# GRU layer, expert-choice routed feed-forward, and residual add to the output

A Trainium2 kernel in raw Bass, and a series of changes to it. Each change is traced through the code, then its result is given.

The kernel steps a GRU over `T` steps, with the tensor engine forming gate sums in PSUM, the scalar engine doing presets and tanh, and the vector engine forming the new state, which stays on chip in `tok` as the `NT` = 32 blocks that `tile(n)` returns. Router scores are then searched for each expert's threshold in rounds of counting, while the tensor engine multiplies the tiles by the expert weights in PSUM banks that `bank(n)`, from tile 12 on, takes from a ring of `BANKS = 6`. The scalar engine presets each bank with the expert bias (`ffn_preset`) and copies tiles 12 to 20 back to `tok` between and after the rounds (`ffn_stored`); tiles 21 to 31 stay in PSUM until the vector engine reads them (`ffn_done`). The final vector loop follows `OUT_ORDER`, scales each tile by its routing weight, adds the reloaded input `xs_tile(n)` and raises `out_ready`. The sync and scalar queues store alternate tiles, and `stored` counts the completed stores.

## The inputs

The reference program's inputs, by name, type and shape:

~~~text
x: float32 [16, 256, 512]
cond_2048: float32 [16, 512]
L0_cond_W_ih: float32 [512, 1536]
L0_cond_W_hh: float32 [512, 1536]
L0_cond_b_ih: float32 [1536]
L0_cond_b_hh: float32 [1536]
L0_ffn_router_w: float32 [512, 16]
L0_ffn_router_b: float32 [16]
L0_ffn_expert_w: float32 [512, 512]
L0_ffn_expert_b: float32 [512]
~~~

## The kernel

This version passes the check below. Parts that the changes do not touch are left out, as marked.

~~~python
import concourse.bass as bass
from concourse import mybir
from contextlib import ExitStack
def gru_expert_choice_kernel(nc, x, cond, w_ih, w_hh, b_ih, b_hh, router_w, router_b, expert_w, expert_b, out):
    F32, F16, BF16, U16 = mybir.dt.float32, mybir.dt.float16, mybir.dt.bfloat16, mybir.dt.uint16
    ALU = mybir.AluOpType
    ACT = mybir.ActivationFunctionType
    AX = mybir.AxisListType
    B, T, D = x.shape
    NE = router_w.shape[1]
    P = 128
    Q = 32
    J = P // Q
    K = D // P
    KH = K // 2
    G = 3
    S = Q // B
    TT = P // B
    NT = T // TT
    NB = T // S
    CAP = (B * T) // NE
    NG = 4
    NI = P // NE
    QUAD = 4
    SEG = B * NG
    HC = KH * Q
    IN, R_, Z_, HN = 0, HC, 2 * HC, 3 * HC
    GC = 4 * HC
    PAIRS = 3
    GROUP = 2 * S
    GROUPS = T // GROUP
    UPPER_ROUNDS, LOWER_ROUNDS = 14 // 2, 16 // 2
    XS = 16
    SOFT_AT, EXP_AT = [4, 5, 6, 12, 13, 14, 15], 7
    PAD = P
    IN_LOOP = 12
    UNITS = K * 4
    FIRST = 18
    PORTIONS = [4, 3, 3, 3, 3]
    TURN = GROUP * len(PORTIONS)
    BANKS = 6
    LAST_UNITS, SOFTMAX_UNITS, ROUND_UNITS, SHORT_UNITS = [3, 6, 6, 6], 20, 10, 4
    EVACUATED = 9
    IN_PSUM = IN_LOOP + EVACUATED
    PSUM_PLACES = [0, 1, 2, 3, 4, 9, 14, 18, 22, 27, 31]
    stored_tiles, psum_tiles = iter(range(IN_PSUM)), iter(range(IN_PSUM, NT))
    OUT_ORDER = [next(psum_tiles if i in PSUM_PLACES else stored_tiles) for i in range(NT)]
    FFN_LOADS = (3 + NI + K) * 16
    X_DMAS = J * S * 16
    x_blocks = x.rearrange("b (n r j) (k i c) -> n i r b (j k) c", j=J, r=S, k=K, i=J)
    x_rows = x.rearrange("b (n t) d -> n b t d", t=TT)
    out_rows = out.rearrange("b (n t) d -> n b t d", t=TT)
    ctx = ExitStack()
    with ctx:
        def sb(name, shape, dt=F32):
            return ctx.enter_context(nc.sbuf_tensor(name, shape, dt))
        def pb(name, shape):
            return ctx.enter_context(nc.psum_tensor(name, shape, F32))
        def sem(name):
            return ctx.enter_context(nc.semaphore(name))
        whh = sb("whh", [P, K, G, D])
        wih = sb("wih", [P, K, 1 + G, D])
        we = sb("we", [P, K, D])
# ... lines 64 to 85 left out
        new_n = [sb(f"new_n{a}", [P, KH, B]) for a in range(2)]
        def tile(n):
            return tok[:, PAD + n * D:PAD + (n + 1) * D]
        x_first = tile(NT - 2)
        h0 = tile(NT - 3)[0:B, :]
        h0_t = tile(NT - 1)[:, 0:K * B]
        ident = tile(NT - 4)[:, 0:P]
        ones = tile(NT - 4)[0:1, P:P + Q]
        bih, bhh = (tok[0:1, PAD + n * D:PAD + (n + G) * D].rearrange("p (g c) -> p g c", g=G) for n in (NT - 8, NT - 12))
        xs = sb("xs", [P, XS, D])
        def xs_tile(n):
            late = n - XS
            if late < 0:
                return xs[:, n, :]
            if late < K * G:
                return whh[:, late // G, late % G, :]
            return w_sums[:, :, :, :, :].rearrange("p s k g c -> p (s k g c)")[:, (late - K * G) * D:(late - K * G + 1) * D]
        free = [wih[:, c // G, c % G, :] for c in range(G * K)]
        chosen, above, tie, prefix, rank = (free[c] for c in range(5))
        lower = free[7].bitcast(U16)[:, 0:D]
        junk = [free[9].bitcast(U16)[:, 0:D], free[10].bitcast(U16)[:, 0:D], free[11].bitcast(U16)[:, 0:D]]
        scores_by_expert = sb("scores_by_expert", [P, D])
        Sc = scores_by_expert[:, :]
        upper_bits = sb("upper_bits", [P, D], U16)
        upper = upper_bits[:, :]
        by_token_scores = sb("by_token_scores", [P, P])
        scores = by_token_scores[:, :].rearrange("p (n e) -> p n e", e=NE)
        same_expert = sb("same_expert", [P, P], F16)
        before = sb("before", [P, P], F16)
        group_of = sb("group_of", [P, NI])
        row = sb("row", [P, P // NE])
        row_inv = sb("row_inv", [P, P // NE])
        thr_upper = sb("thr_upper", [P, 1])
        thr_lower = sb("thr_lower", [P, 1])
        thr = sb("thr", [P, 1])
        target = sb("target", [P, 3])
# ... lines 122 to 129 left out
        R = sb("R", [P, SEG], F16)
# ... lines 131 to 142 left out
        weight_ps = gates[1][1][:, 2 * SEG:2 * SEG + NG * NI]
        def bank(n):
            return ffn_ps if n < IN_LOOP else ffn_ring[(n - IN_LOOP) % BANKS]
        wih_loaded = [sem(f"wih_loaded{kc}") for kc in range(K)]
# ... lines 147 to 182 left out
        p7_done = sem("p7_done")
        p7_taken = sem("p7_taken")
        p7_added = sem("p7_added")
        gh_done = [sem(f"gh_done{a}") for a in range(2)]
        th_ready = [sem(f"th_ready{a}") for a in range(2)]
        u_ready = [sem(f"u_ready{a}") for a in range(2)]
        v_ready = [sem(f"v_ready{a}") for a in range(2)]
        n_ready = [sem(f"n_ready{a}") for a in range(2)]
        zT_ready = [sem(f"zT_ready{a}") for a in range(2)]
        nT_ready = [sem(f"nT_ready{a}") for a in range(2)]
        new_n_ready = [sem(f"new_n_ready{a}") for a in range(2)]
        h_ready = [sem(f"h_ready{a}") for a in range(2)]
        half_h_ready = sem("half_h_ready")
        ffn_preset = sem("ffn_preset")
        ffn_done = sem("ffn_done")
        ffn_stored = sem("ffn_stored")
        log_done = sem("log_done")
        soft = sem("soft")
        log_taken = sem("log_taken")
        soft_exp = sem("soft_exp")
        shifted = sem("shifted")
        cand_ready = sem("cand_ready")
        cnt_own = sem("cnt_own")
        cnt_all = sem("cnt_all")
        thr_moved = sem("thr_moved")
        thr_turned = sem("thr_turned")
        key_ready = sem("key_ready")
        cnt_act = sem("cnt_act")
        reached_ready = sem("reached_ready")
        R_ready = sem("R_ready")
        R_summed = sem("R_summed")
        chosen_ready = sem("chosen_ready")
        weight_done = sem("weight_done")
        xs_loaded = [sem(f"xs_loaded{p}") for p in range(4)]
        out_ready = sem("out_ready")
        stored = sem("stored")
        ctx.enter_context(nc.allow_low_precision(reason="whole numbers of at most D, exact in float16"))
        block = ctx.enter_context(nc.Block())
        @block.sync
        def _(sp):
            def load_x(n):
                for i in range(J):
                    for r in range(S):
                        rows = slice(Q * i + B * r, Q * i + B * (r + 1))
                        sp.dma_start(x_in[rows, n % 2, :].rearrange("p (jk c) -> p jk c", c=Q),
                                     x_blocks[n, i, r]).then_inc(x_loaded[n % 2], 16)
            sp.dma_start(x_first, x_rows[0]).then_inc(first_loaded, 16)
            for kc in range(K):
                sp.dma_start(wih[:, kc, 1:, :].rearrange("p g d -> p (g d)"),
                             w_ih[kc * P:(kc + 1) * P, :]).then_inc(wih_loaded[kc], 16)
            for kc in range(K):
                sp.dma_start(whh[:, kc, :, :].rearrange("p g d -> p (g d)"),
                             w_hh[kc * P:(kc + 1) * P, :]).then_inc(whh_loaded[kc], 16)
            sp.wait_ge(whh_loaded[K - 1], 16)
            load_x(1)
            sp.wait_ge(start_zeroed, 2)
            for hi in range(2):
                sp.dma_start(wr[:, hi, :, hi * NE:(hi + 1) * NE],
                             router_w.rearrange("(k p) e -> p k e", p=P)).then_inc(ffn_w_loaded, 16)
            for i in range(NI):
                sp.dma_start(br[i * NE:(i + 1) * NE, :],
                             router_b.rearrange("(e o) -> e o", o=1)).then_inc(ffn_w_loaded, 16)
            sp.dma_start(be[:, :], expert_b.partition_broadcast(P)).then_inc(ffn_w_loaded, 16)
            def load_xs(n):
                sp.dma_start(xs_tile(n), x_rows[n]).then_inc(xs_loaded[n // 8], 16)
            for n in range(2, NT):
                if n >= 3:
                    sp.wait_ge(xT_ready, (n - 1) * K)
                load_x(n)
                if n == 2:
                    for k in range(K):
                        sp.wait_ge(h_ready[1], 4 + k)
                        sp.dma_start(we[:, k, :], expert_w[k * P:(k + 1) * P, :]).then_inc(ffn_w_loaded, 16)
                if n - 2 < XS:
                    load_xs(n - 2)
            sp.wait_ge(gh_done[1], T)
            for n in range(XS, NT):
                if n > XS:
                    sp.wait_ge(cnt_all, n - XS)
                load_xs(n)
            for i in range(0, NT, 2):
                sp.wait_ge(out_ready, i + 1)
                sp.dma_start(out_rows[OUT_ORDER[i]], tile(OUT_ORDER[i])).then_inc(stored, 16)
            sp.wait_ge(stored, NT * 16)
        @block.gpsimd
        def _(pool):
            step = 0
            def then_step(ins):
                nonlocal step
                step += 1
                ins.then_inc(masks_step, 1)
                pool.wait_ge(masks_step, step)
            def fill(out_, columns, p):
                return nc.gpsimd.affine_select(out=out_, in_=out_, pattern=[*[[0, c] for c in columns], [-1, NE]],
                                               compare_op=ALU.not_equal, fill=1.0, base=-p, channel_multiplier=1)
            nc.gpsimd.memset(ones, 1.0).then_inc(ones_ready, 1)
            then_step(nc.gpsimd.memset(ident, 0.0))
            nc.gpsimd.affine_select(out=ident, in_=ident, pattern=[[-1, P]], compare_op=ALU.not_equal, fill=1.0, base=0,
                                    channel_multiplier=1).then_inc(ident_ready, 1)
            nc.gpsimd.memset(tok[:, 0:PAD], 0.0).then_inc(pad_cleared, 1)
            then_step(nc.gpsimd.memset(same_expert[:, :], 0.0))
            then_step(nc.gpsimd.memset(before[:, :], 0.0))
            then_step(nc.gpsimd.memset(group_of[:, :], 1.0))
            for i in range(NI):
                then_step(fill(same_expert[:, :], [NI], NE * i))
            by_group = before[:, :].rearrange("p (j h e) -> p j h e", j=J, h=2)
            for j in range(J):
                for hi in range(2):
                    p = Q * j + NE * hi
                    if j + 1 < J:
                        then_step(fill(by_group[:, j + 1:, hi, :], [J - 1 - j], p))
                    if hi == 0:
                        then_step(fill(by_group[:, :, 1, :], [J], p))
            then_step(nc.gpsimd.affine_select(out=group_of[:, :], in_=group_of[:, :], pattern=[[-NE, NI]],
                                              compare_op=ALU.is_ge, fill=0.0, base=0, channel_multiplier=1))
            nc.gpsimd.affine_select(out=group_of[:, :], in_=group_of[:, :], pattern=[[NE, NI]], compare_op=ALU.is_ge,
                                    fill=0.0, base=NE - 1, channel_multiplier=-1).then_inc(masks_ready, 1)
        @block.scalar
        def _(act):
            act.dma_start(bih[:, 0, :], b_ih.rearrange("(o g c) -> o g c", o=1, g=G)[:, 2]).then_inc(b_loaded, 16)
            act.dma_start(bih[:, 1:, :], b_ih.rearrange("(o g c) -> o g c", o=1, g=G)[:, 0:2]).then_inc(b_loaded, 16)
            act.dma_start(bhh, b_hh.rearrange("(o g c) -> o g c", o=1, g=G)).then_inc(b_loaded, 16)
            act.dma_start(h0, cond).then_inc(h0_loaded, 16)
            act.wait_ge(start_zeroed, 1)
            nc.scalar.activation(warm[:, 1:2], warm[:, 0:1], ACT.Tanh)
            def preset_bank(ps, a):
                return nc.scalar.activation(ps[:, 0:GC], bias[:, a, :], ACT.Copy)
            def preset_hn(ps, a):
                return nc.scalar.activation(ps[:, HN:GC], bias[:, a, HN:GC], ACT.Copy)
            def begin_group(g):
                preset_hn(gates[2 * g % PAIRS][1], 1)
                preset_bank(gates[2 * g % PAIRS][0], 0).then_inc(first_preset, 1)
            def copy_p1(g):
                act.wait_ge(p1_done, g)
                first, second = gates[2 * g % PAIRS]
                nc.scalar.activation(second[:, IN:HN], first[:, IN:HN], ACT.Copy).then_inc(p1_copied, 1)
            def copy_p6(g):
                third, fourth = gates[(2 * g + 1) % PAIRS]
                if g == 1:
                    act.wait_ge(bias_turned, 1)
                preset_bank(fourth, 1).then_inc(fourth_preset, 1)
                preset_hn(third, 0)
                act.wait_ge(p6_done, g)
                nc.scalar.activation(third[:, IN:HN], gates[2 * g % PAIRS][1][:, IN:HN], ACT.Copy).then_inc(p6_copied, 1)
            def take_p5(g):
                act.wait_ge(p5_done, g)
                nc.scalar.activation(p5[:, :], gates[(2 * g + 1) % PAIRS][1][:, IN:HN], ACT.Copy).then_inc(p5_taken, 1)
            def take_p7(g):
                act.wait_ge(p7_done, g)
                nc.scalar.activation(p7[:, :], gates[(2 * g + 1) % PAIRS][0][:, IN:HN], ACT.Copy).then_inc(p7_taken, 1)
            def tanh_rz(t, a):
                act.wait_ge(gh_done[a], t + 1)
                nc.scalar.activation(th[a][:, :, :].rearrange("p g c -> p (g c)"), gates[t // S % PAIRS][a][:, R_:HN], ACT.Tanh,
                                     scale=0.5).then_inc(th_ready[a], 1)
            def tanh_n(t, a):
                act.wait_ge(v_ready[a], t + 1)
                nc.scalar.activation(n_t[a][:, :], v[a][:, :], ACT.Tanh).then_inc(n_ready[a], 1)
            def preset_ffn(n):
                earlier = [m for m in range(min(n, IN_PSUM)) if bank(m) is bank(n)]
                if earlier:
                    act.wait_ge(ffn_stored, earlier[-1] + 1)
                nc.scalar.activation(bank(n)[:, :], be[:, :], ACT.Copy).then_inc(ffn_preset, 1)
            def store_ffn(n):
                act.wait_ge(ffn_done, n + 1)
                act.wait_ge(log_done, n // QUAD + 1)
                nc.scalar.activation(tile(n), bank(n)[:, :], ACT.Copy).then_inc(ffn_stored, 1)
            def exp_scores(g):
                act.wait_ge(shifted, g + 1)
                nc.scalar.activation(scores, scores, ACT.Exp).then_inc(soft_exp, 1)
            act.wait_ge(bias_summed, 1)
            for a in range(2):
                nc.scalar.activation(bias[:, a, :], gates[0][a][:, 0:GC], ACT.Copy).then_inc(bias_ready, 1)
            act.wait_ge(bias_ready, 2)
            for a in range(2):
                preset_bank(gates[1][a], a).then_inc(preset[a], 1)
            act.wait_ge(h0_ready, 1)
            begin_group(1)
            for t in range(T):
# ... lines 361 to 377 left out
                if t == FIRST - GROUP:
                    act.wait_ge(ffn_w_loaded, FFN_LOADS)
                    preset_ffn(0)
                n, portion = divmod(t - FIRST + GROUP, TURN)
# ... lines 382 to 394 left out
            def count_third(r, key):
                act.wait_ge(cand_ready, r)
                nc.scalar.activation(junk[2], key, ACT.Sign, bias=cand[:, 2:3],
                                     accum_out=cnt[:, 2:3]).then_inc(cnt_act, 1)
            for r in range(1, UPPER_ROUNDS + LOWER_ROUNDS + 1):
                if r == 1 or r == UPPER_ROUNDS + 1:
                    act.wait_ge(key_ready, NG if r == 1 else NG + 1)
                count_third(r, upper if r <= UPPER_ROUNDS else lower)
                if r % 2:
                    store_ffn(IN_LOOP + r // 2)
                else:
                    preset_ffn(IN_LOOP + BANKS + r // 2 - 1)
            preset_ffn(IN_LOOP + EVACUATED + BANKS - 2)
            store_ffn(IN_PSUM - 1)
            preset_ffn(IN_PSUM + BANKS - 1)
            for i in range(NT):
                if OUT_ORDER[i] >= IN_PSUM and OUT_ORDER[i] + BANKS < NT:
                    act.wait_ge(out_ready, i + 1)
                    preset_ffn(OUT_ORDER[i] + BANKS)
                if i % 2:
                    act.wait_ge(out_ready, i + 1)
                    act.dma_start(out_rows[OUT_ORDER[i]], tile(OUT_ORDER[i])).then_inc(stored, 16)
        @block.tensor
        def _(pe):
            def by_tile(w, kc, a):
                return w[:, kc, 0:G, a * HC * J:(a + 1) * HC * J].rearrange("p g (k j c) -> p j g k c", j=J, c=Q)
            def project(q, a, kc):
                for j in range(J):
                    mm = nc.tensor.matmul(gates[q][a][Q * j:Q * (j + 1), IN:HN].rearrange("b (g k c) -> b g k c", g=G, k=KH),
                                          xT[:, 0, kc, Q * q:Q * (q + 1)], by_tile(wih, kc, a)[:, j],
                                          start=False, stop=(kc == K - 1), skip_group_check=True)
                return mm
            def product(ps, rows, columns):
                for k in range(KH):
                    for j in range(J):
                        mm = nc.tensor.matmul(ps[Q * j:Q * (j + 1), IN:HN].rearrange("b (g k c) -> b g k c", g=G, k=KH),
                                              rows(k), columns(k, j), start=False, stop=(k == KH - 1), skip_group_check=True)
                return mm
            def part(half, a):
                return lambda k, j: by_tile(wih, half * KH + k, a)[:, j]
            def t3(k, j):
                return wih[:, 0:G, G, k * HC * J:(k + 1) * HC * J].rearrange("p g (k j c) -> p j g k c", j=J, c=Q)[:, j]
            def w_sum(i):
                return lambda k, j: w_sums[:, i, k, :, :].rearrange("p g (k j c) -> p j g k c", j=J, c=Q)[:, j]
            def x_part(g, block, half):
                n, first = g // 2, (g % 2 * 2 + block) * Q
                return lambda k: xT[:, n % 2, half * KH + k, first:first + Q]
            def x_sum(g, i):
                return lambda k: xS[:, g // 2 % 2, i - 1, k, g % 2, :]
# ... lines 444 to 472 left out
            def recurrent(t, a, kc):
# ... lines 474 to 484 left out
                if kc == K - 1:
                    mm.then_inc(gh_done[a], 1)
            def step(t):
                if t:
# ... lines 489 to 495 left out
                            recurrent(t, a, kc)
                    return
                for kc in range(KH):
                    recurrent(t, 0, kc)
                if t % S == 1:
                    pe.wait_ge(v_ready[1], t)
                recurrent(t, 1, 0)
                pe.wait_ge(h_ready[1], t)
                for kc in range(KH, K):
                    recurrent(t, 0, kc)
                for kc in range(1, K):
                    recurrent(t, 1, kc)
            unit = 0
            def expert(units, widest=1):
                nonlocal unit
                last = min(unit + units, NT * UNITS)
                while unit < last:
                    n, kc, quarter = unit // UNITS, unit % UNITS // 4, unit % 4
                    width = widest if quarter == 0 and unit + widest <= last else 1
                    unit += width
                    cols = slice(quarter * P, (quarter + width) * P)
                    if kc == 0 and quarter == 0:
                        pe.wait_ge(ffn_preset, n + 1)
                    for j in range(J):
                        mm = nc.tensor.matmul(bank(n)[Q * j:Q * (j + 1), cols], tile(n)[:, kc * P + Q * j:kc * P + Q * (j + 1)],
                                              we[:, kc, cols], start=False, stop=(kc == K - 1), skip_group_check=True)
                    if kc == K - 1 and quarter + width == 4:
                        mm.then_inc(ffn_done, 1)
            def router(quad):
                g, hi = quad // 2, quad % 2
                if hi == 0 and g:
                    pe.wait_ge(log_taken, g)
                for kc in range(K):
                    if quad == NT // QUAD - 1 and kc % KH == 0:
                        pe.wait_ge(h_ready[kc // KH], T)
                    for j in range(J):
                        mm = nc.tensor.matmul(log_ps[Q * j:Q * (j + 1), g, :], wr[:, hi, kc, :],
                                              tile(quad * QUAD + j)[:, kc * P:(kc + 1) * P],
                                              start=False, stop=(kc == K - 1), skip_group_check=True)
                mm.then_inc(log_done, 1)
            def set_bits(ps):
                for j in range(J):
                    mm = nc.tensor.matmul(ps[Q * j:Q * (j + 1), :], zeros16[:, 0:Q], zeros16[:, :], start=True, stop=True,
                                          skip_group_check=True)
                return mm
# ... lines 541 to 546 left out
            for k in range(K):
                mm = nc.tensor.matmul(ffn_ps[:, k * P:(k + 1) * P], x_first[:, k * P:(k + 1) * P], ident,
                                      start=False, stop=True, skip_group_check=True)
            mm.then_inc(x_first_turned, 1)
            pe.wait_ge(h0_loaded, 16)
            for k in range(K):
                mm = nc.tensor.matmul(gates[2][0][:, k * B:(k + 1) * B], h0[:, k * P:(k + 1) * P], ident[0:B, 0:B],
                                      start=False, stop=True, skip_group_check=True)
            mm.then_inc(h0_turned, 1)
            pe.wait_ge(ones_ready, 1)
            pe.wait_ge(b_loaded, 3 * 16)
            for a in range(2):
                for b, first in ((bih, IN), (bhh, R_)):
                    for j in range(J):
                        mm = nc.tensor.matmul(gates[0][a][Q * j:Q * (j + 1), first:first + G * HC]
                                              .rearrange("b (g k c) -> b g k c", g=G, k=KH), ones,
                                              b[:, :, a * HC * J:(a + 1) * HC * J].rearrange("p g (k j c) -> p j g k c", j=J, c=Q)[:, j],
                                              start=False, stop=(b is bhh), skip_group_check=True)
            mm.then_inc(bias_summed, 1)
            pe.wait_ge(xT_ready, K)
            for q in range(2):
                for a in range(2):
                    pe.wait_ge(bias_ready if q == 0 else preset[a], a + 1 if q == 0 else 1)
                for kc in range(K):
                    pe.wait_ge(wih_turned, kc + 1)
                    for a in range(2):
                        mm = project(q, a, kc)
                    if q == 1 and kc == KH - 1:
                        mm.then_inc(plain_used, 1)
            pe.wait_ge(pad_cleared, 1)
            for t in range(T):
# ... lines 578 to 592 left out
            def sum_counts(own, third=None):
                if third is not None:
                    pe.wait_ge(cnt_act, third)
                pe.wait_ge(cnt_own, own)
                c = 1 if third is None else 3
                nc.tensor.matmul(cnt_ps[:, 0:c], same_expert[:, :], cnt[:, 0:c],
                                 start=True, stop=True).then_inc(cnt_all, 1)
            pe.wait_ge(masks_ready, 1)
            for r in range(1, UPPER_ROUNDS + 1):
# ... lines 602 to 605 left out
            for r in range(UPPER_ROUNDS + 2, UPPER_ROUNDS + LOWER_ROUNDS + 2):
                sum_counts(r, r - 1)
                expert(ROUND_UNITS if r < UPPER_ROUNDS + LOWER_ROUNDS + 1 else SHORT_UNITS)
            sum_counts(UPPER_ROUNDS + LOWER_ROUNDS + 2)
            expert(SHORT_UNITS)
            pe.wait_ge(R_ready, 1)
            nc.tensor.matmul(R_total_ps, same_expert[:, :], R[:, :], start=True, stop=True)
            nc.tensor.matmul(R_before_ps, before[:, :], R[:, :], start=True, stop=True).then_inc(R_summed, 1)
            expert(ROUND_UNITS + SHORT_UNITS)
            for g in range(NG):
                pe.wait_ge(chosen_ready, g + 1)
                mm = nc.tensor.matmul(weight_ps[:, g * NI:(g + 1) * NI], chosen[:, g * P:(g + 1) * P],
                                      group_of[:, :], start=True, stop=True, skip_group_check=True)
            mm.then_inc(weight_done, 1)
            expert(NT * UNITS, widest=4)
        @block.vector
        def _(dve):
            V = nc.vector
            V.memset(zeros16[:, :], 0.0).then_inc(zeros16_ready, 1)
            V.memset(warm[:, :], 0.0).then_inc(start_zeroed, 1)
            V.memset(wr[:, :, :, :], 0.0).then_inc(start_zeroed, 1)
            V.memset(zeros[:, :], 0.0)
            def turn_x(n, k):
                if k == 0:
                    dve.wait_ge(x_loaded[n % 2], (n + 1) // 2 * X_DMAS)
                V.transpose(xT[:, n % 2, k, :].rearrange("p (r j b) -> p j r b", r=S, j=J),
                            x_in[:, n % 2, :].rearrange("p (j k c) -> p k j c", j=J, k=K)[:, k]).then_inc(xT_ready, 1)
            def sum_x(n, i):
                by_part = xT[:, n % 2, :, :].rearrange("p (half k) (g block q) -> p half block k g q", half=2, g=2, block=2)
                a11, a21, a12, a22 = (by_part[:, half, block] for half in range(2) for block in range(2))
                s1, s2 = (xS[:, n % 2, c] for c in range(2))
                in0, in1, op = {1: (a21, a22, ALU.add), 2: (s1, a11, ALU.subtract), 3: (a11, a21, ALU.subtract),
                                4: (a12, s2, ALU.subtract)}[i]
                if i == 1:
                    dve.wait_ge(xT_ready, (n + 1) * K)
                if i == 2 or i == 4:
                    dve.wait_ge(xS_ready, n * 4 + i // 2)
                V.tensor_tensor(xS[:, n % 2, i - 1], in0, in1, op).then_inc(xS_ready, 1)
            def add_p5(g):
                dve.wait_ge(p5_taken, g)
                second = gates[2 * g % PAIRS][1]
                V.tensor_tensor(second[:, IN:HN], second[:, IN:HN], p5[:, :], ALU.add).then_inc(p5_added, 1)
            def add_p7(g):
                dve.wait_ge(p7_taken, g)
                fourth = gates[(2 * g + 1) % PAIRS][1]
                V.tensor_tensor(fourth[:, IN:HN], fourth[:, IN:HN], p7[:, :], ALU.add).then_inc(p7_added, 1)
            dve.wait_ge(x_first_turned, 1)
            for k in range(K):
# ... lines 654 to 657 left out
            dve.wait_ge(h0_ready, 1)
            V.tensor_scalar(half_h[:, :, :], h0_t.rearrange("p (k b) -> p k b", k=K), 0.5, None, ALU.mult).then_inc(half_h_ready, 1)
            for kc in range(K):
                dve.wait_ge(wih_loaded[kc], 16)
                V.tensor_copy(wih[:, kc, 0, :], wih[:, kc, G, :]).then_inc(wih_turned, 1)
            for i in range(1, 5):
                sum_x(0, i)
# ... lines 665 to 669 left out
            dve.wait_ge(w_summed, 1)
            V.tensor_tensor(w_sums[:, 0], T3, b11, ALU.add).then_inc(w_summed, 1)
            dve.wait_ge(w_summed, 2)
            V.tensor_tensor(w_sums[:, 1], b21, w_sums[:, 0], ALU.subtract).then_inc(w_summed, 1)
# ... lines 674 to 679 left out
            def step(t):
# ... lines 681 to 685 left out
                def take_r(a):
                    dve.wait_ge(th_ready[a], t + 1)
                    V.scalar_tensor_tensor(u[a][:, :], th[a][:, 0, :], 1.0, ps[a][:, HN:GC], ALU.add, ALU.mult).then_inc(u_ready[a], 1)
                def add_in(a):
                    dve.wait_ge(u_ready[a], t + 1)
                    V.scalar_tensor_tensor(v[a][:, :], u[a][:, :], 0.5, ps[a][:, IN:R_], ALU.mult, ALU.add).then_inc(v_ready[a], 1)
                def turn_z(a):
                    V.transpose(zT[a][:, :, :].rearrange("p k q -> p (k q)"), th[a][:, 1, :]).then_inc(zT_ready[a], 1)
                def take_z(a):
                    dve.wait_ge(zT_ready[a], t + 1)
                    dve.wait_ge(half_h_ready, t + 1)
                    V.scalar_tensor_tensor(z_h[a][:, :, :], zT[a][:, :, rows], 1.0, half_h[:, chunks[a], :], ALU.add, ALU.mult)
                def turn_n(a):
                    dve.wait_ge(n_ready[a], t + 1)
                    V.transpose(nT[a][:, :, :].rearrange("p k q -> p (k q)"), n_t[a][:, :]).then_inc(nT_ready[a], 1)
                def take_n(a):
                    dve.wait_ge(nT_ready[a], t + 1)
                    V.scalar_tensor_tensor(new_n[a][:, :, :], zT[a][:, :, rows], 1.0, nT[a][:, :, rows],
                                           ALU.subtract, ALU.mult).then_inc(new_n_ready[a], 1)
                def new_state(a):
                    dve.wait_ge(new_n_ready[a], t + 1)
                    V.scalar_tensor_tensor(by_chunk[:, chunks[a]], new_n[a][:, :, :], -0.5, z_h[a][:, :, :],
                                           ALU.mult, ALU.add).then_inc(h_ready[a], 1)
# ... lines 709 to 726 left out
            def mark(ins):
                nonlocal chain
                chain += 1
                ins.then_inc(soft, 1)
                return chain
            def link(ins):
                mark(ins)
                dve.wait_ge(soft, chain)
            def soften(g, i):
                cols = slice(g * P, (g + 1) * P)
                def by_row(of):
                    return of[:, :].unsqueeze(2).broadcast_to([P, P // NE, NE])
# ... lines 739 to 759 left out
            def start_search(thr_part, rounds):
                V.memset(thr_part[:, :], 0.0)
                for c in range(3):
                    unit = float(1 << 2 * rounds - 2)
                    V.memset(steps[:, 0, c:c + 1], (unit, 2 * unit, -3 * unit)[c])
                    V.memset(steps[:, 0, 3 + c:4 + c], (unit, unit, -unit)[c])
                    last = V.memset(cand[:, c:c + 1], (unit, 2 * unit, 0.5 - 3 * unit)[c])
                last.then_inc(cand_ready, 1)
# ... lines 768 to 796 left out
            def count(key):
                for c in range(2):
                    last = V.tensor_scalar(junk[c], key, cand[:, c:c + 1], None, ALU.is_ge, ALU.add,
                                           accum_out=cnt[:, c:c + 1])
                last.then_inc(cnt_own, 1)
            def prepare(thr_part, new, moved):
                V.tensor_scalar(thr_away[:, :], thr_part[:, :], -1.0, 0.5, ALU.mult, ALU.add).then_inc(thr_turned, 1)
                V.tensor_scalar(steps[:, 1 - new, :], steps[:, new, :], 0.25, None, ALU.mult)
                V.scalar_tensor_tensor(base[:, 0:2], steps[:, new, 0:2], 0.25, thr_part[:, :].broadcast_to([P, 2]),
                                       ALU.mult, ALU.add)
                dve.wait_ge(thr_turned, moved + 1)
                V.scalar_tensor_tensor(base[:, 2:3], steps[:, new, 2:3], 0.25, thr_away[:, :], ALU.mult, ALU.add)
            def reach(r, moved):
                dve.wait_ge(cnt_all, r)
                V.scalar_tensor_tensor(reached[:, :], cnt_ps[:, 0:3], 1.0, target[:, :], ALU.mult, ALU.is_ge,
                                       accum_out=n_reached[:, :]).then_inc(reached_ready, 1)
                dve.wait_ge(reached_ready, moved + 1)
            def move(out_, thr_part, last_steps):
                V.scalar_tensor_tensor(out_, steps[:, last_steps, 3:4], n_reached[:, :], thr_part[:, :],
                                       ALU.mult, ALU.add).then_inc(thr_moved, 1)
            def refine(r, moved, thr_part, key, new, turned):
                reach(r, moved)
                V.scalar_tensor_tensor(cand[:, :], steps[:, 1 - new, 3:6], n_reached[:, :],
                                       base[:, :], ALU.mult, ALU.add).then_inc(cand_ready, 1)
                move(thr_part[:, :], thr_part, 1 - new)
                dve.wait_ge(cand_ready, moved + 2)
                count(key)
                dve.wait_ge(thr_moved, moved + 1)
                prepare(thr_part, new, turned)
# ... lines 826 to 841 left out
            V.tensor_scalar(target[:, 2:3], cnt_ps[:, 0:1], -2.0, float(2 * CAP - B * T), ALU.mult, ALU.add)
            dve.wait_ge(key_ready, NG + 1)
            count(lower)
            prepare(thr_lower, 0, UPPER_ROUNDS)
            LOW = UPPER_ROUNDS + 2
# ... lines 847 to 849 left out
            ALL_ROUNDS = UPPER_ROUNDS + LOWER_ROUNDS
# ... lines 851 to 855 left out
            S_by_token = Sc.rearrange("p (g b t) -> p b g t", g=NG, b=B)
            V.tensor_scalar(above, Sc, thr[:, :], None, ALU.is_gt, ALU.add, accum_out=cnt[:, 0:1]).then_inc(cnt_own, 1)
            link(V.tensor_scalar(tie.rearrange(by_token, b=B, g=NG), S_by_token, thr[:, :], None, ALU.is_equal))
            V.tensor_reduce(R[:, :], tie.rearrange("p (s t) -> p s t", s=SEG), AX.X, ALU.add).then_inc(R_ready, 1)
            prefix_set = mark(V.tensor_tensor_scan(prefix, tie, zeros16[:, :], 0.0, ALU.add, ALU.add))
            dve.wait_ge(cnt_all, ALL_ROUNDS + 2)
# ... lines 862 to 872 left out
            link(V.scalar_tensor_tensor(offset[:, :], offset[:, :], need[:, :], R_before_ps,
                                        ALU.subtract, ALU.add))
            link(V.tensor_scalar(fit[:, :], offset[:, :], -1.0, 0.0, ALU.mult, ALU.max))
            link(V.tensor_tensor(prefix.rearrange("p (s t) -> p s t", s=SEG), rank.rearrange("p (s t) -> p s t", s=SEG),
                                 fit[:, :].unsqueeze(2).broadcast_to([P, SEG, TT]), ALU.is_le))
            fits = prefix.rearrange("p (b g t) -> p g b t", b=B, g=NG)
            for g in range(NG):
                cols = slice(g * P, (g + 1) * P)
                V.tensor_tensor(chosen[:, cols].rearrange("p (b t) -> p b t", b=B),
                                above[:, cols].rearrange("p (b t) -> p b t", b=B), fits[:, g],
                                ALU.mult).then_inc(chosen_ready, 1)
            dve.wait_ge(weight_done, 1)
            link(V.tensor_copy(weight[:, :, :], weight_ps.rearrange("p (g i) -> p g i", g=NG)))
            for p in range(4):
                dve.wait_ge(xs_loaded[p], 8 * 16)
            for n in OUT_ORDER:
                if n < IN_PSUM:
                    dve.wait_ge(ffn_stored, n + 1)
                else:
                    dve.wait_ge(ffn_done, n + 1)
                g, i = n // 8, 2 * (n % QUAD) + n // QUAD % 2
                V.scalar_tensor_tensor(tile(n), tile(n) if n < IN_PSUM else bank(n)[:, :], weight[:, g, i:i + 1],
                                       xs_tile(n),
                                       ALU.mult, ALU.add).then_inc(out_ready, 1)
_INS = ["x", "cond_2048", "L0_cond_W_ih", "L0_cond_W_hh", "L0_cond_b_ih", "L0_cond_b_hh", "L0_ffn_router_w",
        "L0_ffn_router_b", "L0_ffn_expert_w", "L0_ffn_expert_b"]
def kernel(**inputs):
    import numpy as _np
    import concourse.bacc as _bacc
    from concourse import mybir as _mybir
    from concourse.bass_utils import run_bass_kernel_spmd as _run
    nc = _bacc.Bacc("TRN2", target_bir_lowering=False, num_devices=1)
    arrays, args = {}, []
    for name in _INS:
        a = _np.ascontiguousarray(inputs[name])
        arrays[f"in_{name}"] = a
        args.append(nc.dram_tensor(f"in_{name}", a.shape, _mybir.dt.from_np(a.dtype), kind="ExternalInput").ap())
    shape = inputs["x"].shape
    args.append(nc.dram_tensor("out", shape, _mybir.dt.from_np(_np.dtype("float32")), kind="ExternalOutput").ap())
    gru_expert_choice_kernel(nc, *args)
    r = _run(nc, [arrays], core_ids=[0])
    return r.results[0]["out"]
~~~

## The check

Each version is built for the chip and then run in the instruction-level simulator with its race detector on. The run must end, and the outputs must be finite and agree with the reference within bounds. A version can fail by a data race (a PSUM bank conflict among them), a semaphore race, a deadlock, NaN or inf, wrong values, a read of memory that it has not written, or a refusal by the build. The simulator fills memory that was never written with NaN and refuses most reads of bytes that still belong to an earlier tile.

## Change 1, to the kernel above

~~~diff
--- before.py
+++ after.py
@@ -45,6 +45,7 @@
     PSUM_PLACES = [0, 1, 2, 3, 4, 9, 14, 18, 22, 27, 31]
     stored_tiles, psum_tiles = iter(range(IN_PSUM)), iter(range(IN_PSUM, NT))
     OUT_ORDER = [next(psum_tiles if i in PSUM_PLACES else stored_tiles) for i in range(NT)]
+    HALVES = [slice(0, D // 2), slice(D // 2, D)]
     FFN_LOADS = (3 + NI + K) * 16
     X_DMAS = J * S * 16
     x_blocks = x.rearrange("b (n r j) (k i c) -> n i r b (j k) c", j=J, r=S, k=K, i=J)
@@ -195,6 +196,7 @@
         half_h_ready = sem("half_h_ready")
         ffn_preset = sem("ffn_preset")
         ffn_done = sem("ffn_done")
+        last_done = sem("last_done")
         ffn_stored = sem("ffn_stored")
         log_done = sem("log_done")
         soft = sem("soft")
@@ -263,7 +265,9 @@
             for i in range(0, NT, 2):
                 sp.wait_ge(out_ready, i + 1)
                 sp.dma_start(out_rows[OUT_ORDER[i]], tile(OUT_ORDER[i])).then_inc(stored, 16)
-            sp.wait_ge(stored, NT * 16)
+            sp.wait_ge(out_ready, NT + 1)
+            sp.dma_start(out_rows[NT - 1][:, :, HALVES[1]], xs_tile(NT - 1)[:, HALVES[1]]).then_inc(stored, 16)
+            sp.wait_ge(stored, (NT + 1) * 16)
         @block.gpsimd
         def _(pool):
             step = 0
@@ -408,7 +412,7 @@
             store_ffn(IN_PSUM - 1)
             preset_ffn(IN_PSUM + BANKS - 1)
             for i in range(NT):
-                if OUT_ORDER[i] >= IN_PSUM and OUT_ORDER[i] + BANKS < NT:
+                if OUT_ORDER[i] >= IN_PSUM and OUT_ORDER[i] + BANKS < NT + 1:
                     act.wait_ge(out_ready, i + 1)
                     preset_ffn(OUT_ORDER[i] + BANKS)
                 if i % 2:
@@ -508,7 +512,7 @@
             unit = 0
             def expert(units, widest=1):
                 nonlocal unit
-                last = min(unit + units, NT * UNITS)
+                last = min(unit + units, (NT - 1) * UNITS)
                 while unit < last:
                     n, kc, quarter = unit // UNITS, unit % UNITS // 4, unit % 4
                     width = widest if quarter == 0 and unit + widest <= last else 1
@@ -521,6 +525,15 @@
                                               we[:, kc, cols], start=False, stop=(kc == K - 1), skip_group_check=True)
                     if kc == K - 1 and quarter + width == 4:
                         mm.then_inc(ffn_done, 1)
+            def last_tile():
+                n = NT - 1
+                for half, cols in enumerate(HALVES):
+                    pe.wait_ge(ffn_preset, n + half + 1)
+                    for kc in range(K):
+                        for j in range(J):
+                            mm = nc.tensor.matmul(bank(n + half)[Q * j:Q * (j + 1), cols], tile(n)[:, kc * P + Q * j:kc * P + Q * (j + 1)],
+                                                  we[:, kc, cols], start=False, stop=(kc == K - 1), skip_group_check=True)
+                    mm.then_inc(last_done, 1)
             def router(quad):
                 g, hi = quad // 2, quad % 2
                 if hi == 0 and g:
@@ -618,6 +631,7 @@
                                       group_of[:, :], start=True, stop=True, skip_group_check=True)
             mm.then_inc(weight_done, 1)
             expert(NT * UNITS, widest=4)
+            last_tile()
         @block.vector
         def _(dve):
             V = nc.vector
@@ -885,7 +899,7 @@
             link(V.tensor_copy(weight[:, :, :], weight_ps.rearrange("p (g i) -> p g i", g=NG)))
             for p in range(4):
                 dve.wait_ge(xs_loaded[p], 8 * 16)
-            for n in OUT_ORDER:
+            for n in OUT_ORDER[:NT - 1]:
                 if n < IN_PSUM:
                     dve.wait_ge(ffn_stored, n + 1)
                 else:
@@ -894,6 +908,10 @@
                 V.scalar_tensor_tensor(tile(n), tile(n) if n < IN_PSUM else bank(n)[:, :], weight[:, g, i:i + 1],
                                        xs_tile(n),
                                        ALU.mult, ALU.add).then_inc(out_ready, 1)
+            for half, cols in enumerate(HALVES):
+                dve.wait_ge(last_done, half + 1)
+                V.scalar_tensor_tensor(xs_tile(NT - 1)[:, cols], bank(NT - 1 + half)[:, cols], weight[:, NG - 1, NI - 1:NI],
+                                       xs_tile(NT - 1)[:, cols], ALU.mult, ALU.add).then_inc(out_ready, 1)
 _INS = ["x", "cond_2048", "L0_cond_W_ih", "L0_cond_W_hh", "L0_cond_b_ih", "L0_cond_b_hh", "L0_ffn_router_w",
         "L0_ffn_router_b", "L0_ffn_expert_w", "L0_ffn_expert_b"]
 def kernel(**inputs):
~~~

The change computes the last tile in two column halves in two banks, puts the results in `xs_tile(NT - 1)`, and adds a store of the second half. Two things are to be checked: whether the scalar queue's store at `i == NT - 1` reads the buffer that holds the result, and whether `bank(NT)` is free and preset before `last_tile` accumulates into it.

`OUT_ORDER[31]` is 31, so at `i == NT - 1` the scalar queue still issues `act.dma_start(out_rows[OUT_ORDER[i]], tile(OUT_ORDER[i]))` once `out_ready` reaches 32. The vector engine writes both halves to `xs_tile(NT - 1)[:, cols]`, and `tile(NT - 1)` still holds the matmul input. This store reads the wrong buffer, and it covers all 512 columns.

`bank(NT)` is ring entry 20 % 6 = 2, last used by tile 26. `OUT_ORDER[9]` is 26 and 26 + 6 < 33, so its preset waits for `out_ready` 10, after that tile was read. This place holds.

The new sync store writes `out_rows[NT - 1][:, :, HALVES[1]]`, columns that the scalar store also writes. One waits for `out_ready` 32, the other for 33, and the sync engine waits on `stored` only afterwards. The Trainium skill's page "DMA: Bandwidth & Descriptors" gives a waited completion semaphore as the only order between copies. The two writes race. The stale first half would show only when the outputs are compared, so the race is met first.

Verdict: it fails with a data race.

Result: the version failed with a data race.

~~~text
RaceCondition: Single-core race (core 0)
WRITE(out) without proper synchronization with prior op WRITE(out) that updates stored to 512, but this WRITE only waited on stored >= 0. Both are SDMA packets (numbered per (queue, engine) ring, over the whole run, in the order their producers registered them): prior is packets on HWDGE queue of Activation (qActDynamicHW) engines 0,1,2,3,4,5,6,7,8,9,10,11,12,13,14,15 (#19 on engine 0); current is packets on HWDGE queue of SP (qSPDynamicHW) engines 0,1,2,3,4,5,6,7,8,9,10,11,12,13,14,15 (#320 on engine 0): different DMA queues, and nothing but a waited semaphore orders packets across queues. Re [cut]
[cut]
~~~

## Change 2, to the kernel above

~~~diff
--- before.py
+++ after.py
@@ -45,6 +45,7 @@
     PSUM_PLACES = [0, 1, 2, 3, 4, 9, 14, 18, 22, 27, 31]
     stored_tiles, psum_tiles = iter(range(IN_PSUM)), iter(range(IN_PSUM, NT))
     OUT_ORDER = [next(psum_tiles if i in PSUM_PLACES else stored_tiles) for i in range(NT)]
+    HALVES = [slice(0, D // 2), slice(D // 2, D)]
     FFN_LOADS = (3 + NI + K) * 16
     X_DMAS = J * S * 16
     x_blocks = x.rearrange("b (n r j) (k i c) -> n i r b (j k) c", j=J, r=S, k=K, i=J)
@@ -195,6 +196,7 @@
         half_h_ready = sem("half_h_ready")
         ffn_preset = sem("ffn_preset")
         ffn_done = sem("ffn_done")
+        last_done = sem("last_done")
         ffn_stored = sem("ffn_stored")
         log_done = sem("log_done")
         soft = sem("soft")
@@ -263,7 +265,9 @@
             for i in range(0, NT, 2):
                 sp.wait_ge(out_ready, i + 1)
                 sp.dma_start(out_rows[OUT_ORDER[i]], tile(OUT_ORDER[i])).then_inc(stored, 16)
-            sp.wait_ge(stored, NT * 16)
+            sp.wait_ge(out_ready, NT + 1)
+            sp.dma_start(out_rows[NT - 1][:, :, HALVES[1]], xs_tile(NT - 1)[:, HALVES[1]]).then_inc(stored, 16)
+            sp.wait_ge(stored, (NT + 1) * 16)
         @block.gpsimd
         def _(pool):
             step = 0
@@ -413,7 +417,8 @@
                     preset_ffn(OUT_ORDER[i] + BANKS)
                 if i % 2:
                     act.wait_ge(out_ready, i + 1)
-                    act.dma_start(out_rows[OUT_ORDER[i]], tile(OUT_ORDER[i])).then_inc(stored, 16)
+                    cols = HALVES[0] if i == NT - 1 else slice(0, D)
+                    act.dma_start(out_rows[OUT_ORDER[i]][:, :, cols], tile(OUT_ORDER[i])[:, cols]).then_inc(stored, 16)
         @block.tensor
         def _(pe):
             def by_tile(w, kc, a):
@@ -508,7 +513,7 @@
             unit = 0
             def expert(units, widest=1):
                 nonlocal unit
-                last = min(unit + units, NT * UNITS)
+                last = min(unit + units, (NT - 1) * UNITS)
                 while unit < last:
                     n, kc, quarter = unit // UNITS, unit % UNITS // 4, unit % 4
                     width = widest if quarter == 0 and unit + widest <= last else 1
@@ -521,6 +526,15 @@
                                               we[:, kc, cols], start=False, stop=(kc == K - 1), skip_group_check=True)
                     if kc == K - 1 and quarter + width == 4:
                         mm.then_inc(ffn_done, 1)
+            def last_tile():
+                n = NT - 1
+                pe.wait_ge(ffn_preset, n + 1)
+                for cols in HALVES:
+                    for kc in range(K):
+                        for j in range(J):
+                            mm = nc.tensor.matmul(bank(n)[Q * j:Q * (j + 1), cols], tile(n)[:, kc * P + Q * j:kc * P + Q * (j + 1)],
+                                                  we[:, kc, cols], start=False, stop=(kc == K - 1), skip_group_check=True)
+                    mm.then_inc(last_done, 1)
             def router(quad):
                 g, hi = quad // 2, quad % 2
                 if hi == 0 and g:
@@ -618,6 +632,7 @@
                                       group_of[:, :], start=True, stop=True, skip_group_check=True)
             mm.then_inc(weight_done, 1)
             expert(NT * UNITS, widest=4)
+            last_tile()
         @block.vector
         def _(dve):
             V = nc.vector
@@ -885,7 +900,7 @@
             link(V.tensor_copy(weight[:, :, :], weight_ps.rearrange("p (g i) -> p g i", g=NG)))
             for p in range(4):
                 dve.wait_ge(xs_loaded[p], 8 * 16)
-            for n in OUT_ORDER:
+            for n in OUT_ORDER[:NT - 1]:
                 if n < IN_PSUM:
                     dve.wait_ge(ffn_stored, n + 1)
                 else:
@@ -894,6 +909,10 @@
                 V.scalar_tensor_tensor(tile(n), tile(n) if n < IN_PSUM else bank(n)[:, :], weight[:, g, i:i + 1],
                                        xs_tile(n),
                                        ALU.mult, ALU.add).then_inc(out_ready, 1)
+            for half, cols in enumerate(HALVES):
+                dve.wait_ge(last_done, half + 1)
+                V.scalar_tensor_tensor(tile(NT - 1)[:, cols], bank(NT - 1)[:, cols], weight[:, NG - 1, NI - 1:NI],
+                                       xs_tile(NT - 1)[:, cols], ALU.mult, ALU.add).then_inc(out_ready, 1)
 _INS = ["x", "cond_2048", "L0_cond_W_ih", "L0_cond_W_hh", "L0_cond_b_ih", "L0_cond_b_hh", "L0_ffn_router_w",
         "L0_ffn_router_b", "L0_ffn_expert_w", "L0_ffn_expert_b"]
 def kernel(**inputs):
~~~

The change computes the last tile in two column halves of one bank, writes the results to `tile(NT - 1)`, and stores each half separately. Two things are to be checked: whether the vector step on `HALVES[0]` is ordered against the tensor engine's `HALVES[1]` accesses to `tile(NT - 1)` and `bank(NT - 1)`, and whether the sync queue's last store reads the buffer holding `HALVES[1]`.

`last_tile` issues K × J = 16 matmuls per half, all into `bank(n)` with `n = NT - 1`, and raises `last_done` after each 16. At `last_done` 1 the vector engine reads `bank(NT - 1)[:, cols]`, columns 0 to 255 on all 128 partitions. No wait stands between the halves on the tensor engine, so it goes on writing columns 256 to 511. A bank holds 512 fp32 columns, so both halves lie in one bank and the same quadrants. The Trainium skill's page "PSUM — Partial Sum Buffer" states that such a pair collides even on disjoint columns. The read and those writes are unordered.

The same step also overwrites columns of `tile(NT - 1)` that the second half's matmuls with `kc` 0 and 1 still read. The bank is met first, as an input is read before the output is written.

The sync queue stores `xs_tile(NT - 1)[:, HALVES[1]]`, while the result goes to `tile(NT - 1)`. That stores plain input rows, which only the final comparison would reveal, after the bank conflict.

Verdict: it fails with a data race.

Result: the version failed with a data race.

~~~text
PsumBankConflict: PSUM bank conflict (core 0): DVE READ(gates21) and the earlier PE WRITE(gates21) both use PSUM bank 5, partitions 0-31, and nothing orders them: the earlier instruction is PE instruction #13712 and engine DVE is only synchronized with PE instructions through #13703. Two engines may not access one 2048-byte PSUM bank within the same 32-partition quadrant at the same time, reads included and whether or not their bytes overlap (here partitions 0-31 on PE and 0-127 on DVE): the bank is one single-ported RAM per partition and the hardware does not arbitrate. On trn2 the NEFF runs to completion and NRT reports TRAINIUM_NC_ERROR_TYPE_PSUM_COLLISION (NRT_EXEC_COMPLETED_WITH_ERR, code 1004), a colliding read can return corrupted data and a colliding Activation or DVE write is mostly dropped; measured for every pairing of a PE write, an Activation read or write and a DVE read or write in one block, clean across quadrants and across banks. Order the two with a semaphore wait, or put them on different banks. (neuron-cc's scheduler fences such pairs, in a pass concourse does not run; Tile serializes the accesses to each PSUM bank.)
[cut]
~~~

## Change 3, to the kernel above

~~~diff
--- before.py
+++ after.py
@@ -45,6 +45,7 @@
     PSUM_PLACES = [0, 1, 2, 3, 4, 9, 14, 18, 22, 27, 31]
     stored_tiles, psum_tiles = iter(range(IN_PSUM)), iter(range(IN_PSUM, NT))
     OUT_ORDER = [next(psum_tiles if i in PSUM_PLACES else stored_tiles) for i in range(NT)]
+    HALVES = [slice(0, D // 2), slice(D // 2, D)]
     FFN_LOADS = (3 + NI + K) * 16
     X_DMAS = J * S * 16
     x_blocks = x.rearrange("b (n r j) (k i c) -> n i r b (j k) c", j=J, r=S, k=K, i=J)
@@ -195,6 +196,7 @@
         half_h_ready = sem("half_h_ready")
         ffn_preset = sem("ffn_preset")
         ffn_done = sem("ffn_done")
+        last_done = sem("last_done")
         ffn_stored = sem("ffn_stored")
         log_done = sem("log_done")
         soft = sem("soft")
@@ -263,7 +265,9 @@
             for i in range(0, NT, 2):
                 sp.wait_ge(out_ready, i + 1)
                 sp.dma_start(out_rows[OUT_ORDER[i]], tile(OUT_ORDER[i])).then_inc(stored, 16)
-            sp.wait_ge(stored, NT * 16)
+            sp.wait_ge(out_ready, NT + 1)
+            sp.dma_start(out_rows[NT - 1][:, :, HALVES[1]], xs_tile(NT - 1)[:, HALVES[1]]).then_inc(stored, 16)
+            sp.wait_ge(stored, (NT + 1) * 16)
         @block.gpsimd
         def _(pool):
             step = 0
@@ -408,12 +412,15 @@
             store_ffn(IN_PSUM - 1)
             preset_ffn(IN_PSUM + BANKS - 1)
             for i in range(NT):
-                if OUT_ORDER[i] >= IN_PSUM and OUT_ORDER[i] + BANKS < NT:
+                if OUT_ORDER[i] >= IN_PSUM and OUT_ORDER[i] + BANKS < NT + 1:
                     act.wait_ge(out_ready, i + 1)
                     preset_ffn(OUT_ORDER[i] + BANKS)
                 if i % 2:
                     act.wait_ge(out_ready, i + 1)
-                    act.dma_start(out_rows[OUT_ORDER[i]], tile(OUT_ORDER[i])).then_inc(stored, 16)
+                    if i < NT - 1:
+                        act.dma_start(out_rows[OUT_ORDER[i]], tile(OUT_ORDER[i])).then_inc(stored, 16)
+                    else:
+                        act.dma_start(out_rows[i][:, :, HALVES[0]], xs_tile(i)[:, HALVES[0]]).then_inc(stored, 16)
         @block.tensor
         def _(pe):
             def by_tile(w, kc, a):
@@ -508,7 +515,7 @@
             unit = 0
             def expert(units, widest=1):
                 nonlocal unit
-                last = min(unit + units, NT * UNITS)
+                last = min(unit + units, (NT - 1) * UNITS)
                 while unit < last:
                     n, kc, quarter = unit // UNITS, unit % UNITS // 4, unit % 4
                     width = widest if quarter == 0 and unit + widest <= last else 1
@@ -521,6 +528,15 @@
                                               we[:, kc, cols], start=False, stop=(kc == K - 1), skip_group_check=True)
                     if kc == K - 1 and quarter + width == 4:
                         mm.then_inc(ffn_done, 1)
+            def last_tile():
+                n = NT - 1
+                for half, cols in enumerate(HALVES):
+                    pe.wait_ge(ffn_preset, n + half + 1)
+                    for kc in range(K):
+                        for j in range(J):
+                            mm = nc.tensor.matmul(bank(n + half)[Q * j:Q * (j + 1), cols], tile(n)[:, kc * P + Q * j:kc * P + Q * (j + 1)],
+                                                  we[:, kc, cols], start=False, stop=(kc == K - 1), skip_group_check=True)
+                    mm.then_inc(last_done, 1)
             def router(quad):
                 g, hi = quad // 2, quad % 2
                 if hi == 0 and g:
@@ -618,6 +634,7 @@
                                       group_of[:, :], start=True, stop=True, skip_group_check=True)
             mm.then_inc(weight_done, 1)
             expert(NT * UNITS, widest=4)
+            last_tile()
         @block.vector
         def _(dve):
             V = nc.vector
@@ -885,7 +902,7 @@
             link(V.tensor_copy(weight[:, :, :], weight_ps.rearrange("p (g i) -> p g i", g=NG)))
             for p in range(4):
                 dve.wait_ge(xs_loaded[p], 8 * 16)
-            for n in OUT_ORDER:
+            for n in OUT_ORDER[:NT - 1]:
                 if n < IN_PSUM:
                     dve.wait_ge(ffn_stored, n + 1)
                 else:
@@ -894,6 +911,10 @@
                 V.scalar_tensor_tensor(tile(n), tile(n) if n < IN_PSUM else bank(n)[:, :], weight[:, g, i:i + 1],
                                        xs_tile(n),
                                        ALU.mult, ALU.add).then_inc(out_ready, 1)
+            for half, cols in enumerate(HALVES):
+                dve.wait_ge(last_done, half + 1)
+                V.scalar_tensor_tensor(xs_tile(NT - 1)[:, cols], bank(NT - 1 + half)[:, cols], weight[:, NG - 1, NI - 1:NI],
+                                       xs_tile(NT - 1)[:, cols], ALU.mult, ALU.add).then_inc(out_ready, 1)
 _INS = ["x", "cond_2048", "L0_cond_W_ih", "L0_cond_W_hh", "L0_cond_b_ih", "L0_cond_b_hh", "L0_ffn_router_w",
         "L0_ffn_router_b", "L0_ffn_expert_w", "L0_ffn_expert_b"]
 def kernel(**inputs):
~~~

The change computes the last tile in two column halves in two banks, writes the results over `xs_tile(NT - 1)`, and stores each half from there. Two things are to be checked: whether `bank(NT)` is released by its earlier tile and preset before `last_tile` accumulates into it, and whether the `out_ready` and `stored` counts cover each half's result and store.

`bank(NT)` is ring entry (32 - 12) % 6 = 2, used before by tiles 14, 20 and 26. In `preset_ffn(32)` the list `earlier` ends with 20, so the scalar engine awaits `ffn_stored` 21. Tile 26 is `OUT_ORDER[9]`, and 26 + 6 < `NT + 1`, so `act.wait_ge(out_ready, i + 1)` awaits the tenth vector result, which read that bank. With one preset per tile from 0, tiles 31 and 32 bring `ffn_preset` to 32 and 33, the counts `last_tile` awaits. The bank is free and preset.

`OUT_ORDER[:NT - 1]` gives 31 increments of `out_ready`, and the halves make 32 and 33. Each half awaits `last_done`, set by its last matmul; matmuls complete in program order (the Trainium skill, "TensorE: Matmul & The Clock Gate"). The scalar store awaits 32, the sync store 33, and their columns are disjoint. 33 stores of 16 meet `(NT + 1) * 16`. The results go to `xs_tile(NT - 1)`, which those matmuls do not read, and the halves use separate banks.

Verdict: it passes the check.

Result: the version passed the check.

## Change 4, on top of change 3

~~~diff
--- before.py
+++ after.py
@@ -417,10 +417,8 @@
                     preset_ffn(OUT_ORDER[i] + BANKS)
                 if i % 2:
                     act.wait_ge(out_ready, i + 1)
-                    if i < NT - 1:
-                        act.dma_start(out_rows[OUT_ORDER[i]], tile(OUT_ORDER[i])).then_inc(stored, 16)
-                    else:
-                        act.dma_start(out_rows[i][:, :, HALVES[0]], xs_tile(i)[:, HALVES[0]]).then_inc(stored, 16)
+                    cols = HALVES[0] if i == NT - 1 else slice(0, D)
+                    act.dma_start(out_rows[OUT_ORDER[i]][:, :, cols], tile(OUT_ORDER[i])[:, cols]).then_inc(stored, 16)
         @block.tensor
         def _(pe):
             def by_tile(w, kc, a):
@@ -913,7 +911,7 @@
                                        ALU.mult, ALU.add).then_inc(out_ready, 1)
             for half, cols in enumerate(HALVES):
                 dve.wait_ge(last_done, half + 1)
-                V.scalar_tensor_tensor(xs_tile(NT - 1)[:, cols], bank(NT - 1 + half)[:, cols], weight[:, NG - 1, NI - 1:NI],
+                V.scalar_tensor_tensor(tile(NT - 1)[:, cols], bank(NT - 1 + half)[:, cols], weight[:, NG - 1, NI - 1:NI],
                                        xs_tile(NT - 1)[:, cols], ALU.mult, ALU.add).then_inc(out_ready, 1)
 _INS = ["x", "cond_2048", "L0_cond_W_ih", "L0_cond_W_hh", "L0_cond_b_ih", "L0_cond_b_hh", "L0_ffn_router_w",
         "L0_ffn_router_b", "L0_ffn_expert_w", "L0_ffn_expert_b"]
~~~

The change moves the last tile's vector output from `xs_tile(NT - 1)` to `tile(NT - 1)` and makes the scalar queue store its first half from there. Two things are to be checked: whether the sync queue's store of `HALVES[1]` reads the buffer that receives that half, and whether the matmuls of `last_tile` have finished reading `tile(NT - 1)` before the vector engine writes it.

The sync queue waits for `out_ready` 33 and stores `xs_tile(NT - 1)[:, HALVES[1]]`, a line this change leaves alone. Both vector halves now write `tile(NT - 1)[:, cols]`, so the stored columns are the loaded input without the expert term. That is a fault of values.

In `last_tile` the matmul takes `tile(n)[:, kc * P + Q * j:kc * P + Q * (j + 1)]`, with `cols` selecting only the output and `we` columns. Each half therefore reads all 512 columns of `tile(NT - 1)`, over 4 × 4 matmuls. `last_done` becomes 1 when the first half's 16 are done, and the vector engine then writes columns 0 to 255 of that tile. The second half's eight matmuls with `kc` 0 and 1 read those same columns. They wait only for `ffn_preset` 33, and the vector step waits only for `last_done` 1, so neither order is enforced.

The write races with those reads, and the second half can be computed from overwritten states. The wrong store would appear only in the final comparison, so the race is met first.

Verdict: it fails with a data race.

Result: the version failed with a data race.

~~~text
RaceCondition: Single-core race (core 0)
WRITE(tok) without proper synchronization with prior op READ(tok) which is PE instruction #13704, but this WRITE is only synchronized with PE instructions through #13703.
Prior Instruction I-18568 :  PE Matmult wait:S[ffn_preset]>=33 out=[dt.float32@gates00_set+256:[[512, 32], [1, 256]]] in=[dt.float32@we_set+256:[[2048, 128], [1, 256]], dt.float32@tok_set+16000:[[16512, 128], [1, 32]]] start_tensor_calc=False stop_tensor_calc=False tile_size=(128, 32) tile_position=(0, 0) 
[cut]
~~~
